# A change to a kernel

A Trainium2 kernel in raw Bass. Each change is traced through the code before it is run; then its result is given, and at the end why.

## The inputs

From the reference program:

~~~python
kernel_name = 'mk_sandwich_d1_jaxref_r8_7fdab2'
_drawn_inputs = setup_inputs
def setup_inputs(seed: int=0):
    np.random.seed(seed)
    _w = jnp.asarray
    def _L0_attn_setup():
        import jax, jax.numpy as jnp
        import numpy as np
        B, T, C, R = (8, 128, 128, 64)
        EPS = 1e-05
        key = jax.random.key(seed)
        ks = jax.random.split(key, 8)
        x = jax.random.normal(ks[0], (B, T, C), dtype=jnp.float32)
        W_attn = jax.random.normal(ks[1], (3 * C, C), dtype=jnp.float32) * 0.02
        W_proj = jax.random.normal(ks[2], (C, C), dtype=jnp.float32) * 0.02
        lora_attn_A = jax.random.normal(ks[3], (C, R), dtype=jnp.float32) * 0.02
        lora_attn_B = jax.random.normal(ks[4], (R, 3 * C), dtype=jnp.float32) * 0.02
        lora_proj_A = jax.random.normal(ks[5], (C, R), dtype=jnp.float32) * 0.02
        lora_proj_B = jax.random.normal(ks[6], (R, C), dtype=jnp.float32) * 0.02
        bn_gamma = jnp.ones((3 * C,), dtype=jnp.float32)
        bn_beta = jnp.zeros((3 * C,), dtype=jnp.float32)
        return {'x': x, 'W_attn': W_attn, 'W_proj': W_proj, 'lora_attn_A': lora_attn_A, 'lora_attn_B': lora_attn_B, 'lora_proj_A': lora_proj_A, 'lora_proj_B': lora_proj_B, 'bn_gamma': bn_gamma, 'bn_beta': bn_beta}
    _L0_attn_in = _L0_attn_setup()
    def _L0_ffn_setup():
        import jax, jax.numpy as jnp
        import numpy as np
        E = 16
        F_C = 2.0
        D = 128
        I = 4 * D
        IS = 2 * D
        B, S = (4, 128)
        key = jax.random.key(seed)
        ks = jax.random.split(key, 8)
        w = 0.02
        return {'hidden_states': jax.random.normal(ks[0], (B, S, D), dtype=jnp.float32), 'gate_w': jax.random.normal(ks[1], (E, D), dtype=jnp.float32) * w, 'Wg': jax.random.normal(ks[2], (E, I, D), dtype=jnp.float32) * w, 'Wu': jax.random.normal(ks[3], (E, I, D), dtype=jnp.float32) * w, 'Wd': jax.random.normal(ks[4], (E, D, I), dtype=jnp.float32) * w, 'Sg': jax.random.normal(ks[5], (IS, D), dtype=jnp.float32) * w, 'Su': jax.random.normal(ks[6], (IS, D), dtype=jnp.float32) * w, 'Sd': jax.random.normal(ks[7], (D, IS), dtype=jnp.float32) * w}
    _L0_ffn_in = _L0_ffn_setup()
    _d = {'L0_attn_x': _L0_attn_in['x'], 'L0_attn_W_attn': _L0_attn_in['W_attn'], 'L0_attn_W_proj': _L0_attn_in['W_proj'], 'L0_attn_lora_attn_A': _L0_attn_in['lora_attn_A'], 'L0_attn_lora_attn_B': _L0_attn_in['lora_attn_B'], 'L0_attn_lora_proj_A': _L0_attn_in['lora_proj_A'], 'L0_attn_lora_proj_B': _L0_attn_in['lora_proj_B'], 'L0_attn_bn_gamma': _L0_attn_in['bn_gamma'], 'L0_attn_bn_beta': _L0_attn_in['bn_beta'], 'L0_ffn_gate_w': _L0_ffn_in['gate_w'], 'L0_ffn_Wg': _L0_ffn_in['Wg'], 'L0_ffn_Wu': _L0_ffn_in['Wu'], 'L0_ffn_Wd': _L0_ffn_in['Wd'], 'L0_ffn_Sg': _L0_ffn_in['Sg'], 'L0_ffn_Su': _L0_ffn_in['Su'], 'L0_ffn_Sd': _L0_ffn_in['Sd']}
    _x0 = _d['L0_attn_x']
    _d['L0_attn_x'] = jax.random.normal(jax.random.fold_in(jax.random.key(seed), 1), (16, 256, 128), dtype=_x0.dtype)
    del _x0
    return _d
def setup_inputs(seed=0):
    import zlib
    import numpy as np
    out = dict(_drawn_inputs(seed))
    spreads = {'L0_attn_bn_gamma': (1.0, 0.2), 'L0_attn_bn_beta': (0.0, 0.1)}
    factors = {}
    for name, (base, spread) in spreads.items():
        noise = np.random.default_rng([zlib.crc32(name.encode()), seed]).standard_normal(out[name].shape)
        drawn = base * np.exp(spread * noise) if base else spread * noise
        out[name] = jnp.asarray(drawn.astype(out[name].dtype))
    for name, factor in factors.items():
        out[name] = (out[name] * factor).astype(out[name].dtype)
    return out
~~~

## The kernel

This version passes the check below. Parts that the changes do not touch are left out, as marked.

~~~python
from contextlib import ExitStack
import concourse.bass as bass
from concourse import mybir
F32 = mybir.dt.float32
BF16 = mybir.dt.bfloat16
F16 = mybir.dt.float16
I32 = mybir.dt.int32
ALU = mybir.AluOpType
ACT = mybir.ActivationFunctionType
AX = mybir.AxisListType.X
P = 128
EPS = 1e-5
MASKED = -1.0e30
ds = bass.ds
def pipeline(eng, body, steps, lo, hi, turn=2):
    for n in range(lo):
        body(n // turn, n % turn)
    with eng.Fori(lo // turn, hi // turn) as h:
        for k in range(turn):
            body(h, k)
    for n in range(hi, steps):
        body(n // turn, n % turn)
def stage(h, k, behind, count, turn=2):
    n = turn * h + k - behind
    if isinstance(n, int) and not 0 <= n < count:
        return None
    return n, h + (k - behind) // turn, (k - behind) % turn
def need(eng, semaphore, value):
    if not isinstance(value, int) or value > 0:
        eng.wait_ge(semaphore, value)
def build(nc, x, low_rank_in, attn_w_in, ffn_w_in, w_experts, out):
    TOK = x.shape[0]
    D = x.shape[1]
    NT = TOK // P
    B = TOK // 256
    R = low_rank_in.shape[0]
    E = w_experts.shape[0]
    CAP = TOK * 2 // E
    NS = CAP // P
    IC = w_experts.shape[2] // (3 * P)
    GU = 2 * IC * P
    SC = (ffn_w_in.shape[1] - E) // (3 * P)
    NG = TOK // 512
    NCH = TOK // P
    ROW = D + E
    DIGITS = 15
    FOUR_BIT = 21
    LEFT = (2 * DIGITS - 2 - FOUR_BIT) // 2 + 1
    UPPER = DIGITS - 8
    SIGNED = 3
    UP64 = 2.0 ** 64
    SCALE = float(D) ** -0.5
    W_UP = 64.0
    XB, OB, AHEAD = 4, 4, 4
    assert D == P and CAP == 512 and E * 8 == P and NCH * E == 512 and NG * 2 == DIGITS + 1
    table = nc.dram_tensor("token_table", [TOK, ROW], F32, kind="Internal").ap()
    SHARES = ((0, 1), (2, 3), (4, 5), (6, 7), (8, 9), (10, 11), (12, 14), (13, 15))
    NPL = len(SHARES)
    planes = [nc.dram_tensor(f"ffn_plane{m}", [TOK, D], F32, kind="Internal").ap() for m in range(NPL)]
    def plane_of(n):
        return [m for m in range(NPL) if n in SHARES[m]][0]
    def opens(n):
        return n == SHARES[plane_of(n)][0]
    def written_before(n):
        share = SHARES[plane_of(n)]
        return share[share.index(n) - 1]
    def closing(m):
        return SHARES[m][-1]
    with ExitStack() as ctx:
        def sb(name, shape, dt=F32):
            return ctx.enter_context(nc.sbuf_tensor(name, shape, dt))
        def sem(name):
            return ctx.enter_context(nc.semaphore(name))
        bank = [ctx.enter_context(nc.psum_tensor(f"bank{i}", [P, 512], F32)) for i in range(8)]
        x_sb = sb("x_sb", [P, NT, D])
        xT = sb("xT", [P, TOK])
# ... lines 77 to 80 left out
        before = sb("before", [P, P], F16)
# ... lines 82 to 150 left out
        sg, su = ffn_w[:, 0:SC * P], ffn_w[:, SC * P:2 * SC * P]
        sd = ffn_w[:, 2 * SC * P:3 * SC * P].rearrange("p (c d) -> p c d", d=D)
# ... lines 153 to 189 left out
        sgelu, sup = early[:, 0:SC, :], early[:, SC:2 * SC, :]
        shid = early[:, 2 * SC:4 * SC, :].rearrange("p (k c) n -> p k c n", k=2)
        hsum = xn[:, :, :, :].rearrange("p g i d -> p (g i d)")[:, 0:TOK].rearrange("p (t d) -> p t d", d=D)
# ... lines 193 to 203 left out
        hid = sb("hid", [P, 2, IC, CAP])
        eo = sb("eo", [P, OB, NS, D])
# ... lines 206 to 265 left out
        sh_gate_done = sem("sh_gate_done")
        sh_up_done = sem("sh_up_done")
        sh_gelu = sem("sh_gelu")
        sh_up = sem("sh_up")
        sh_hid = sem("sh_hid")
        sh_out_done = sem("sh_out_done")
        sh_out_copied = sem("sh_out_copied")
# ... lines 273 to 312 left out
        PER_MAX, PER_IDX = 2, 3
        PLACES = 4
        FIRST, PER = 12, 3
        SOFT = ((0, 3 * NT // 4), (3 * NT // 4, NT))
        SOFT_STEP = B + 3
        A_STEPS, A_LO, A_HI = B + 7, 8, B - 2
        def expert(n):
            return n if 0 <= n < E else None
        x_v = x.rearrange("(t q) d -> q t d", q=P)
        out_v = out.rearrange("(t q) d -> q t d", q=P)
        planes_v = [a.rearrange("(q t) d -> q t d", q=P) for a in planes]
        table_v = table.rearrange("(t q) r -> q t r", q=P)
        zeros = hid[:, 0, 0:2, :].rearrange("p c n -> p (c n)")
        LAST = ((0, 4), (4, 12), (12, 20), (20, 28), (28, 32))
        LAST_LOADS = ((0, 4), (4, 12), (12, 20), (20, 32))
        ON_POOL = (0, 2, 3, 6, 7, 10)
        def normed(g, i, width):
            return xn[:, ds(g, 1), i, 0:width].rearrange("p a d -> p (a d)")
        block = ctx.enter_context(nc.Block())
        @block.sync
        def _(sp):
            for g in range(NG):
                if g >= 4:
                    sp.wait_ge(x_loaded[g % 4], 16 * (g // 4))
                sp.dma_start(x_sb[:, 4 * g:4 * g + 4, :], x_v[:, 4 * g:4 * g + 4, :]).then_inc(x_loaded[g % 4], 16)
            for e in range(2):
# ... lines 339 to 341 left out
            def load_now(n, k):
                need(sp, vals_done, n - 1)
                sp.dma_start(xT_now[:, k, :], xT[:, ds(256 * n, 256)]).then_inc(xT_now_loaded[k], 16)
            def body(h, k):
                if s := stage(h, k, -1, B):
                    load_now(s[0], s[2])
                if s := stage(h, k, 4, B):
                    n, _, kk = s
                    sp.wait_ge(xr_ready, n + 1)
                    sp.dma_start(table_v[:, ds(2 * n, 2), 0:D], xr[:, kk, :, :]).then_inc(xr_stored[kk], 16)
                if s := stage(h, k, 5, B):
                    n, _, kk = s
                    sp.wait_ge(xrT_ready, n + 1)
                    sp.dma_start(xT[:, ds(256 * n, 256)], xrT[:, kk, :]).then_inc(xrT_kept[kk], 16)
            def zero(m, lo, hi):
                rows = planes[m].rearrange("(q r) d -> q (r d)", q=P).rearrange("q (b n) -> q b n", n=1024)
                sp.dma_start(rows[:, lo:hi, :], zeros.unsqueeze(1).to_broadcast([P, hi - lo, 1024])).then_inc(zeroed, 16)
            sp.wait_ge(xT_ready, NG)
            load_now(0, 0)
            pipeline(sp, body, A_STEPS, A_LO, A_HI)
# ... lines 362 to 371 left out
            def load_plane(m):
                n, k = closing(m), m % 2
                sp.wait_ge(scattered[n % OB], 16 * NS * (n // OB + 1))
                need(sp, plane_added, 4 * (m - 1))
                for seg in range(4):
                    t = slice(8 * seg, 8 * seg + 8)
                    sp.dma_start(arrived[k][:, t, :], planes_v[m][:, t, :]).then_inc(plane_loaded[k][seg], 16)
# ... lines 379 to 396 left out
            for g in range(NG):
# ... lines 398 to 400 left out
                sp.dma_start(out_v[:, 4 * g:4 * g + 4, :], x_sb[:, 4 * g:4 * g + 4, :]).then_inc(stored, 16)
            sp.wait_ge(stored, 16 * NG)
        @block.gpsimd
        def _(pool):
            done = [0]
            def step(ins):
                done[0] += 1
                ins.then_inc(consts_step, 1)
                pool.wait_ge(consts_step, done[0])
            def diagonal(tile, value, base, fill_where=ALU.not_equal):
                return nc.gpsimd.affine_select(out=tile, in_=tile, compare_op=fill_where, fill=value, base=base,
                                               pattern=[[-1, tile.shape[-1]]], channel_multiplier=1)
# ... lines 413 to 422 left out
            def first(h, k):
                if s := stage(h, k, 0, NG):
                    g = s[0]
                    pool.wait_ge(ln1_var, g + 1)
                    need(pool, ln1_done_act, 2 * (g - 1))
                    nc.gpsimd.tensor_tensor(rstd[:, k, :], veps[:, k, :], neg_half[:, 0:4],
                                            ALU.pow).then_inc(ln1_rstd, 1)
# ... lines 430 to 461 left out
            def body(h, k):
                if s := stage(h, k, 1, B):
# ... lines 464 to 467 left out
                    for j in range(2):
                        nc.gpsimd.tensor_scalar(eps_psum2[:, kk, j:j + 1], psums[:, kk, j:j + 1], psums[:, kk, j:j + 1], EPS,
                                                ALU.mult, ALU.mult).then_inc(psums_squared, 1)
                if s := stage(h, k, 4, B):
                    n, hh, kk = s
# ... lines 473 to 480 left out
                    nc.gpsimd.tensor_tensor(xr[:, kk, :, :], xr[:, kk, :, :],
                                            rstd2[:, 1 - kk, 2:4].unsqueeze(2).to_broadcast([P, 2, D]),
                                            ALU.mult).then_inc(xr_ready, 1)
                if s := stage(h, k, 2, B + 2):
                    n, _, kk = s
# ... lines 486 to 489 left out
                        pool.sem_inc(pool_waited, 1)
                        nc.gpsimd.tensor_tensor(veps2[:, kk, 0:2], square_sum[:, kk, :], eps_psum2[:, kk, :],
                                                ALU.add).then_inc(f_var, 1)
                        pool.wait_ge(f_var, n + 1)
                    pool.wait_ge(norm_var, n + 1)
                    need(pool, xr_ready, n - 2)
                    nc.gpsimd.tensor_tensor(rstd2[:, kk, :], veps2[:, kk, :], neg_half[:, 0:4],
                                            ALU.pow).then_inc(norm_pow, 1)
            pipeline(pool, body, A_STEPS, A_LO, A_HI)
            with pool.Fori(0, NG // 2) as h:
                for k in range(2):
                    g = 2 * h + k
                    for c in range(SC):
                        pool.wait_ge(sh_gelu, SC * g + c + 1)
                        pool.wait_ge(sh_up, SC * g + c + 1)
                        nc.gpsimd.tensor_tensor(shid[:, k, c, :], sgelu[:, c, :], sup[:, c, :],
                                                ALU.mult).then_inc(sh_hid, 1)
            def gather(n):
                k = n % XB
                pool.wait_ge(idx_step, PER_IDX * (n + 1))
                if n >= XB:
                    pool.wait_ge(xg_turned, n - XB + 1)
                    pool.wait_ge(kept, n - XB + 1)
                pool.sem_inc(pool_waited, 1)
                for t in range(NS):
                    nc.gpsimd.indirect_dma_start(
                        out=xg[:, k, t, :], out_offset=None, in_=table[:, :],
                        in_offset=bass.IndirectOffsetOnAxis(ap=idx[:, n, t:t + 1], axis=0)).then_inc(gathered[k], 16)
            def scatter(n):
# ... lines 519 to 529 left out
                for t in range(NS):
                    if n == E - 1:
                        pool.wait_ge(tail_scaled, t + 1)
                    nc.gpsimd.indirect_dma_start(
                        out=planes[plane_of(n)][:, :],
                        out_offset=bass.IndirectOffsetOnAxis(ap=place[:, n, t:t + 1], axis=0),
                        in_=eo[:, k, t, :], in_offset=None,
                        compute_op=ALU.bypass if opens(n) else ALU.add).then_inc(scattered[k], 16)
            for b in range(2):
                pool.wait_ge(xr_stored[b], 16 * (B // 2))
# ... lines 540 to 546 left out
            def last_shift(n):
                lo, hi = LAST[n]
                pool.wait_ge(fin_var, n + 1)
                nc.gpsimd.tensor_tensor(fin_rstd[:, lo:hi], fin_veps[:, lo:hi], neg_half[:, 0:hi - lo],
                                        ALU.pow).then_inc(fin_pow, 1)
                nc.gpsimd.tensor_scalar(fin_minus[:, lo:hi], fin_mv[:, lo:hi, 0], -1.0, None, ALU.mult).then_inc(fin_pow, 1)
                pool.wait_ge(fin_pow, 2 * n + 2)
                nc.gpsimd.tensor_tensor(fin_less[:, lo:hi], fin_minus[:, lo:hi], fin_rstd[:, lo:hi],
                                        ALU.mult).then_inc(fin_shift, 1)
            def last_adds(n):
                lo, hi = LAST[n]
                for p in range(lo // 2, hi // 2):
                    if p in ON_POOL:
                        pool.wait_ge(fin_normed, 2 * p + 2)
                        t = slice(2 * p, 2 * p + 2)
                        nc.gpsimd.tensor_tensor(x_sb[:, t, :], x_sb[:, t, :], hsum[:, t, :],
                                                ALU.add).then_inc(fin_ready_pool, 1)
# ... lines 564 to 568 left out
        def _(pe):
# ... lines 570 to 628 left out
            nc.tensor.matmul(bank[4][:, 0:1], wns[:, 1, :], bn[:, 7, 0:1], start=True, stop=True).then_inc(fold_pe, 1)
            pe.wait_ge(xT_ready, NG)
            pe.wait_ge(ffn_loaded, 16)
            def body(h, k):
# ... lines 633 to 695 left out
            def turn_queries(n):
                need(pe, z_copied, n)
                need(pe, xrT_ready, n - 6)
                nc.tensor.matmul(bank[0][:, 0:256], mix[:, :], xT[:, ds(256 * n, 256)],
                                 start=True, stop=True).then_inc(z_done, 1)
# ... lines 701 to 704 left out
            for p in range(2):
                pe.wait_ge(soft_dve[p], 5)
            for a in range(4):
                last = nc.tensor.transpose(bank[0][:, a * P:(a + 1) * P],
                                           score[:, 8 * a:8 * a + 8, :].rearrange("p t e -> p (t e)"), ident[:, :])
            last.then_inc(score_turned, 1)
            for b in range(2):
                pe.wait_ge(xrT_kept[b], 16 * (B // 2))
            pe.wait_ge(consts_ready, 2)
            def out_half(g, a):
                if a == 0:
                    pe.wait_ge(sh_hid, SC * (g + 1))
                    need(pe, sh_out_copied, g)
                for j in range(2 * a, 2 * a + 2):
                    for c in range(SC):
                        last = nc.tensor.matmul(bank[5][:, j * D:(j + 1) * D],
                                                shid[:, g % 2, c, j * P:(j + 1) * P], sd[:, c, :],
                                                start=c == 0, stop=c == SC - 1)
                if a == 1:
                    last.then_inc(sh_out_done, 1)
            def sum_counts(i):
                pe.wait_ge(counted, i + 1)
                if i >= SIGNED:
                    pe.wait_ge(counted_act, i - SIGNED + 1)
                nc.tensor.matmul(bank[6][:, 0:7], same_expert[:, :], count[:, :],
                                 start=True, stop=True).then_inc(counts_summed, 1)
            def shared(g):
                for c in range(SC):
                    if SC * g + c == DIGITS:
                        pe.wait_ge(rank_dve, 1)
                        nc.tensor.transpose(bank[0][:, 0:E], least_wide[0:E, :], ident[0:E, 0:E]).then_inc(rank_pe, 1)
                    if g < NG:
                        cols = slice(512 * g, 512 * g + 512)
                        need(pe, sh_gelu, SC * (g - 1) + c + 1)
                        nc.tensor.matmul(bank[1 + c][:, :], sg[:, c * P:(c + 1) * P], xT[:, cols],
                                         start=True, stop=True).then_inc(sh_gate_done, 1)
                        need(pe, sh_up, SC * (g - 1) + c + 1)
                        nc.tensor.matmul(bank[3 + c][:, :], su[:, c * P:(c + 1) * P], xT[:, cols],
                                         start=True, stop=True).then_inc(sh_up_done, 1)
                        if SC * g + c < DIGITS:
                            sum_counts(SC * g + c)
                    if g >= 1:
                        out_half(g - 1, c)
            for g in range(NG):
                shared(g)
            pe.wait_ge(rank_dve, 6)
            for i, a in enumerate((above_sum, equal_sum)):
                nc.tensor.matmul(bank[7][:, i * E:(i + 1) * E], before[:, :], a[:, :, 31], start=True, stop=True)
            nc.tensor.matmul(bank[7][:, 2 * E:3 * E], ones16[:, :], above_sum[:, :, 31],
                             start=True, stop=True).then_inc(rank_pe, 1)
            pe.wait_ge(rank_dve, 11)
            base_wide = chunk_base[:, :].unsqueeze(2).to_broadcast([P, E, 32])
            for i, a in enumerate((above_sum[:, :, :], equal_taken[:, :, :], base_wide)):
                last = nc.tensor.matmul(bank[0][:, :].rearrange("p (e j) -> p e j", j=32), differ[:, :], a,
                                        start=i == 0, stop=i == 2)
            last.then_inc(rank_pe, 1)
            for i, a in enumerate((above_sum[:, :, 31], equal_taken[:, :, 31], chunk_base[:, :])):
                last = nc.tensor.matmul(bank[6][:, 0:E], shift[:, :], a, start=i == 0, stop=i == 2)
            last.then_inc(rank_pe, 1)
            pe.wait_ge(rank_dve, 12)
            pe.wait_ge(rank_act, 1)
            def look_up(n):
                pe.wait_ge(started_ready, n + 1)
                if n >= 1:
                    pe.wait_ge(idx_step, PER_IDX * n)
                for t in range(NS):
                    last = nc.tensor.matmul(bank[0][:, t * 33:t * 33 + 33], started[:, n % 2, t * P:(t + 1) * P],
                                            rank_steps[:, n, :], start=True, stop=True)
                last.then_inc(looked_up, 1)
            def turn_tokens(n):
                k = n % XB
                pe.wait_ge(gathered[k], 16 * NS * (n // XB + 1))
                if n >= 1:
                    pe.wait_ge(xgT_lo_ready, n)
                for t in range(NS):
                    last = nc.tensor.transpose(bank[1][:, t * P:(t + 1) * P], xg[:, k, t, 0:D], ident[:, :])
                last.then_inc(xg_turned, 1)
            def product(dst, k, c):
                cols = slice(c * P, (c + 1) * P)
                nc.tensor.matmul(dst, w_gu_hi[:, k, cols], xgT_hi[:, k, :], start=True, stop=False)
                nc.tensor.matmul(dst, w_gu_hi[:, k, cols], xgT_lo[:, k, :], start=False, stop=False)
                return nc.tensor.matmul(dst, w_gu_lo[:, k, cols], xgT_hi[:, k, :], start=False, stop=True)
            def gate_up(n, c):
                if c == 0:
                    pe.wait_ge(gu_lo_ready, n + 1)
                    pe.wait_ge(gu_hi_ready, n + 1)
                    pe.wait_ge(xgT_hi_ready, n + 1)
                    pe.wait_ge(xgT_lo_ready, n + 1)
                need(pe, gelu_done, IC * n + c - 1)
                product(bank[2 + c % 2][:, :], n % 2, c).then_inc(gate_done, 1)
                need(pe, hid_done, IC * n + c - 1)
                product(bank[4 + c % 2][:, :], n % 2, IC + c).then_inc(up_done, 1)
# ... lines 797 to 802 left out
                for t in range(NS):
                    made = bank[2 + t][:, 0:D] if tail else bank[6 + k][:, t * D:(t + 1) * D]
                    for c in range(IC):
                        last = nc.tensor.matmul(made, hid[:, k, c, t * P:(t + 1) * P],
                                                w_down[:, k, c * P:(c + 1) * P], start=c == 0, stop=c == IC - 1)
                    if tail:
                        last.then_inc(tail_done, 1)
                if not tail:
                    last.then_inc(eo_done, 1)
            for n in range(AHEAD + 1):
                look_up(n)
            shared(NG)
            turn_tokens(0)
            for n in range(E + 1):
                if n < E:
                    gate_up(n, 0)
                if n >= 1:
                    down(n - 1)
                if n < E:
                    gate_up(n, 1)
                if n + 1 < E:
# ... lines 824 to 832 left out
            def sum_before(b):
                if b % 2 == 0:
                    pe.wait_ge(plane_added, 4 * (NPL - 2) + b // 2 + 1)
                nc.tensor.matmul(bank[b][:, :], ident[:, :], hsum[:, 4 * b:4 * b + 4, :], start=True, stop=False)
# ... lines 837 to 844 left out
        def _(act):
# ... lines 846 to 848 left out
            def prepare(part):
                if part == 0:
                    act.wait_ge(prep_pe, 2)
                    nc.scalar.activation(wm_raw[:, :], bank[3][:, 0:384], ACT.Copy).then_inc(prep_act, 1)
                    nc.scalar.activation(wmp[:, :], bank[4][:, 0:D], ACT.Copy).then_inc(prep_act, 1)
                elif part == 1:
                    act.wait_ge(prep_pe, 4)
                    nc.scalar.activation(wmT[:, :].rearrange("p (r k) -> p k r", k=3),
                                         bank[5][:, 0:384].rearrange("p (k r) -> p k r", k=3),
                                         ACT.Copy).then_inc(prep_act, 1)
                    nc.scalar.activation(wmpT[:, :], bank[6][:, 0:P], ACT.Copy).then_inc(prep_act, 1)
                else:
                    act.wait_ge(prep_pe, 6)
                    nc.scalar.activation(wn[:, :, :], bank[3][:, 0:384].rearrange("p (k r) -> p k r", k=3),
                                         ACT.Copy).then_inc(prep_act, 1)
                    nc.scalar.activation(p2T_raw[:, :], bank[4][:, 0:D], ACT.Copy).then_inc(prep_act, 1)
            def first_norm(h, k):
                if s := stage(h, k, 0, NG):
# ... lines 867 to 874 left out
                if s := stage(h, k, 1, NG):
                    g, _, kk = s
                    act.wait_ge(ln1_turned, g + 1)
                    nc.scalar.activation(xT[:, ds(512 * g, 512)], bank[kk][:, :], ACT.Copy).then_inc(xT_ready, 1)
                    if isinstance(g, int) and g < 2:
                        prepare(g + 1)
            pipeline(act, first_norm, NG + 1, 4, NG)
            def body(h, k):
                s0 = stage(h, k, 0, B)
                if s := stage(h, k, 1, B):
                    n, _, kk = s
                    act.wait_ge(probs_turned, n + 1)
                    need(act, f_done, n - 1)
                    nc.scalar.activation(probsT[:, kk, :], bank[3][:, 0:384], ACT.Copy).then_inc(probsT_ready, 1)
                if s := stage(h, k, -1, B):
                    copy_queries(s[0], s[2])
# ... lines 891 to 899 left out
                if s := stage(h, k, 5, B):
# ... lines 901 to 903 left out
                    need(act, xrT_kept[kk], 16 * hh)
                    nc.scalar.activation(xrT[:, kk, :], bank[0][:, 256:512], ACT.Copy).then_inc(xrT_ready, 1)
                if s := stage(h, k, 2, B):
                    n, _, kk = s
# ... lines 908 to 916 left out
            def soft_exponents(p):
                act.wait_ge(soft_dve[p], 2)
                lo, hi = SOFT[p]
                nc.scalar.activation(logit[:, lo:hi, :], logit[:, lo:hi, :], ACT.Exp).then_inc(soft_exp[p], 1)
            def copy_queries(n, k):
                act.wait_ge(z_done, n + 1)
                need(act, scores_done, n - 1)
                nc.scalar.activation(zT[:, k, :], bank[0][:, 0:256], ACT.Identity,
                                     bias=mix_bias[:, 0:1]).then_inc(z_copied, 1)
# ... lines 926 to 929 left out
            act.wait_ge(score_turned, 1)
            nc.scalar.activation(by_expert[:, :], bank[0][:, :], ACT.Copy).then_inc(by_expert_ready, 1)
            def count_signs(i):
                k = i % 2
                act.wait_ge(search_step, FIRST + PER * i)
                nc.scalar.activation(below[:, :], cand[:, k, 3:4].bitcast(F32), ACT.Copy, scale=UP64).then_inc(below_ready, 1)
                act.wait_ge(below_ready, i - SIGNED + 1)
                nc.scalar.activation(signs[:, :], by_expert[:, :], ACT.Sign, bias=below[:, 0:1],
                                     scale=UP64 * (1.0 - 2.0 ** -24), accum_out=count[:, 2:3]).then_inc(counted_act, 1)
            def shared(g):
                if g < NG:
                    for c in range(SC):
                        if SIGNED <= SC * g + c < DIGITS:
                            count_signs(SC * g + c)
                        act.wait_ge(sh_gate_done, SC * g + c + 1)
                        need(act, sh_hid, SC * (g - 1) + c + 1)
                        nc.scalar.activation(sgelu[:, c, :], bank[1 + c][:, :], ACT.Gelu).then_inc(sh_gelu, 1)
                        act.wait_ge(sh_up_done, SC * g + c + 1)
                        nc.scalar.activation(sup[:, c, :], bank[3 + c][:, :], ACT.Copy).then_inc(sh_up, 1)
                if g >= 1:
                    act.wait_ge(sh_out_done, g)
                    nc.scalar.activation(hsum[:, 4 * (g - 1):4 * g, :], bank[5][:, :].rearrange("p (j d) -> p j d", d=D),
                                         ACT.Copy).then_inc(sh_out_copied, 1)
            for g in range(NG):
                shared(g)
            def weights_hi(n):
                k = n % 2
                act.wait_ge(gu_loaded[k], 16 * (n // 2 + 1))
                need(act, up_done, IC * (n - 1))
                nc.scalar.activation(w_gu_hi[:, k, :], w_gu[:, k, :], ACT.Copy, scale=W_UP).then_inc(gu_hi_ready, 1)
            def tokens_hi(n):
                act.wait_ge(xg_turned, n + 1)
                need(act, up_done, IC * (n - 1))
                nc.scalar.activation(xgT_hi[:, n % 2, :], bank[1][:, :], ACT.Copy).then_inc(xgT_hi_ready, 1)
            def gelus(n, c):
                act.wait_ge(gate_done, IC * n + c + 1)
                need(act, hid_done, IC * n + c - 1)
                nc.scalar.activation(gelu[:, c % 2, :], bank[2 + c % 2][:, :], ACT.Gelu,
                                     scale=1.0 / W_UP).then_inc(gelu_done, 1)
            weights_hi(0)
            act.wait_ge(rank_pe, 3)
            nc.scalar.activation(rank_steps[:, :, 0:32], bank[0][:, :].rearrange("p (e j) -> p e j", j=32),
                                 ACT.Copy).then_inc(rank_act, 1)
            shared(NG)
            tokens_hi(0)
            for n in range(E):
                gelus(n, 0)
                if n + 1 < E:
                    weights_hi(n + 1)
                gelus(n, 1)
                if n + 1 < E:
                    tokens_hi(n + 1)
                gelus(n, 2)
                gelus(n, 3)
# ... lines 984 to 989 left out
        def _(dve):
# ... lines 991 to 994 left out
            def stats(h, j, k):
# ... lines 996 to 1007 left out
                dve.wait_ge(ln1_step, 2 + LN1 * (g + 1))
                nc.vector.tensor_scalar(veps[:, k, :], mv[:, k, :, 1], EPS, None, ALU.add).then_inc(ln1_var, 1)
                if before_this:
                    shift_and_norm(g - 1, 1 - k, 1)
            def shift_and_norm(g, k, i):
                if i == 0:
                    dve.wait_ge(ln1_rstd, g + 1)
                    need(dve, ln1_done_act, 2 * (g - 1))
                    nc.vector.scalar_tensor_tensor(out=shiftm[:, k, :], in0=mv[:, k, :, 0], scalar=-1.0,
                                                   in1=rstd[:, k, :], op0=ALU.mult, op1=ALU.mult).then_inc(ln1_shift, 1)
                nc.vector.tensor_scalar(normed(g, i, D), x_sb[:, ds(4 * g + i, 1), :].rearrange("p a d -> p (a d)"),
                                        mv[:, k, i, 0:1], rstd[:, k, i:i + 1], ALU.subtract,
                                        ALU.mult).then_inc(ln1_done, 1)
            for g in range(4):
                stats(0, g, g % 2)
# ... lines 1023 to 1028 left out
            nc.vector.scalar_tensor_tensor(out=p2T[:, :], in0=p2T_mean[:, :].to_broadcast([P, D]), scalar=-1.0 / D,
                                           in1=p2T_raw[:, :], op0=ALU.mult, op1=ALU.add).then_inc(fold_mean, 1)
            for i in range(2):
                shift_and_norm(NG - 1, (NG - 1) % 2, i)
            dve.wait_ge(moments_done, 1)
            nc.vector.tensor_scalar(gram[:, :], bank[2][:, 0:D + 1], 1.0 / TOK, None, ALU.mult).then_inc(fold_dve, 1)
            dve.wait_ge(fold_pe, 1)
            dve.wait_ge(prep_act, 6)
            nc.vector.tensor_tensor(wgram[:, :], bank[3][:, 0:384], wmT[:, :], ALU.mult).then_inc(fold_dve, 1)
            dve.wait_ge(fold_pe, 2)
            nc.vector.tensor_copy(bn[:, 0, :], bank[4][:, 0:3]).then_inc(fold_dve, 1)
            dve.wait_ge(fold_dve, 3)
            nc.vector.tensor_tensor(bn[:, 1, :], bn[:, 0, :], bn[:, 0, :], ALU.mult).then_inc(fold_dve, 1)
            dve.wait_ge(fold_pe, 3)
            dve.wait_ge(fold_dve, 4)
# ... lines 1044 to 1046 left out
            dve.wait_ge(fold_pow, 1)
            nc.vector.tensor_tensor(bn[:, 5, :], bn[:, 4, :], gamma[:, :], ALU.mult).then_inc(fold_dve, 1)
            dve.wait_ge(fold_dve, 7)
            for j in range(2):
                nc.vector.tensor_scalar(wns[:, j, :], wn[:, j, :], bn[:, 5, j:j + 1], None, ALU.mult).then_inc(fold_dve, 1)
            nc.vector.tensor_tensor(bn[:, 6, :], bn[:, 0, :], bn[:, 5, :], ALU.mult).then_inc(fold_dve, 1)
            nc.vector.tensor_scalar(wns[:, 2, :], wn[:, 2, :], bn[:, 5, 2:3], None, ALU.mult).then_inc(fold_dve, 1)
            dve.wait_ge(fold_dve, 10)
            nc.vector.tensor_tensor(bn[:, 7, :], beta[:, :], bn[:, 6, :], ALU.subtract).then_inc(fold_dve, 1)
            dve.wait_ge(fold_dve, 12)
            nc.vector.tensor_copy(bv_wide[:, :], bn[:, 7, 2:3].to_broadcast([P, P])).then_inc(fold_dve, 1)
            dve.wait_ge(fold_pe, 4)
            nc.vector.tensor_scalar(mix[:, :], bank[3][:, 0:D], -SCALE, None, ALU.mult).then_inc(fold_dve, 1)
            dve.wait_ge(fold_pe, 6)
            nc.vector.tensor_scalar(mix_bias[:, :], bank[4][:, 0:1], -SCALE, None, ALU.mult).then_inc(fold_dve, 1)
            nc.vector.tensor_copy(outw[:, 0, :], bank[5][:, 0:D]).then_inc(fold_dve, 1)
            dve.wait_ge(fold_pe, 7)
            nc.vector.tensor_copy(outw[:, 1, :], bank[6][:, 0:D]).then_inc(fold_dve, 1)
            dve.wait_ge(fold_dve, 17)
            def body(h, k):
# ... lines 1067 to 1081 left out
                if s := stage(h, k, 3, B):
                    n, _, kk = s
                    dve.wait_ge(norm_pow, n + 1)
                    for j in range(2):
                        xt = x_sb[:, ds(2 * n + j, 1), :].rearrange("p a d -> p (a d)")
                        nc.vector.scalar_tensor_tensor(out=xt, in0=bank[5 + kk][:, j * D:(j + 1) * D],
                                                       scalar=rstd2[:, kk, j:j + 1],
                                                       in1=xt, op0=ALU.mult, op1=ALU.add).then_inc(x2_ready, 1)
                    for j in range(2):
                        dve.wait_ge(x2_ready, 2 * n + 1 + j)
# ... lines 1092 to 1109 left out
            def soft_less_max(p):
                lo, hi = SOFT[p]
                dve.wait_ge(logits_done, hi // 2)
                lg = bank[(7, 1)[p]][:, 0:(hi - lo) * E].rearrange("p (t e) -> p t e", e=E)
                nc.vector.tensor_reduce(rmax[:, lo:hi], lg, AX, ALU.max).then_inc(soft_dve[p], 1)
                dve.wait_ge(soft_dve[p], 1)
                nc.vector.tensor_tensor(logit[:, lo:hi, :], lg, rmax[:, lo:hi].unsqueeze(2).to_broadcast([P, hi - lo, E]),
                                        ALU.subtract).then_inc(soft_dve[p], 1)
            def soft_divide(p):
                lo, hi = SOFT[p]
                dve.wait_ge(soft_exp[p], 1)
                nc.vector.tensor_reduce(rsum[:, lo:hi], logit[:, lo:hi, :], AX, ALU.add).then_inc(soft_dve[p], 1)
                dve.wait_ge(soft_dve[p], 3)
                nc.vector.reciprocal(rinv[:, lo:hi], rsum[:, lo:hi]).then_inc(soft_dve[p], 1)
                dve.wait_ge(soft_dve[p], 4)
                nc.vector.tensor_tensor(score[:, lo:hi, :], logit[:, lo:hi, :],
                                        rinv[:, lo:hi].unsqueeze(2).to_broadcast([P, hi - lo, E]),
                                        ALU.mult).then_inc(soft_dve[p], 1)
# ... lines 1128 to 1195 left out
                def flat(a):
                    return a[:, :, :].rearrange("p e j -> p (e j)")
# ... lines 1198 to 1218 left out
            def start_slots(n):
                if n >= 2:
                    dve.wait_ge(looked_up, n - 1)
                nc.vector.tensor_scalar(started[:, n % 2, :], slot_row[:, :], first_rank[:, n:n + 1], None,
                                        ALU.is_ge).then_inc(started_ready, 1)
            def index(n):
                dve.wait_ge(looked_up, n + 1)
                lk = bank[0][:, 0:NS * 33].rearrange("p (t j) -> p t j", j=33)
                nc.vector.tensor_tensor(passed[:, :, :], lk[:, :, 0:32], slot_col[:, :, :], ALU.is_le).then_inc(idx_step, 1)
                dve.wait_ge(idx_step, PER_IDX * n + 1)
                nc.vector.tensor_reduce(passed_sum[:, :], passed[:, :, :], AX, ALU.add).then_inc(idx_step, 1)
                dve.wait_ge(idx_step, PER_IDX * n + 2)
                nc.vector.scalar_tensor_tensor(out=idx[:, n, :], in0=lk[:, :, 32], scalar=32.0, in1=passed_sum[:, :],
                                               op0=ALU.mult, op1=ALU.add).then_inc(idx_step, 1)
            def places(b):
                of = slice(PLACES * b, PLACES * (b + 1))
                dve.wait_ge(idx_step, PER_IDX * PLACES * (b + 1))
                nc.vector.tensor_scalar(low_part[:, of, :], idx[:, of, :], P - 1, 5, ALU.bitwise_and,
                                        ALU.logical_shift_left).then_inc(place_step, 1)
                dve.wait_ge(place_step, b + 1)
                nc.vector.scalar_tensor_tensor(out=place[:, of, :], in0=idx[:, of, :], scalar=7, in1=low_part[:, of, :],
                                               op0=ALU.logical_shift_right, op1=ALU.bitwise_or).then_inc(places_ready, 1)
            def add_plane(m, seg):
                t = slice(8 * seg, 8 * seg + 8)
                dve.wait_ge(plane_loaded[m % 2][seg], 16 * (m // 2 + 1))
                if m >= 1:
                    dve.wait_ge(plane_added, 4 * (m - 1) + seg + 1)
                nc.vector.tensor_tensor(hsum[:, t, :], hsum[:, t, :], arrived[m % 2][:, t, :],
                                        ALU.add).then_inc(plane_added, 1)
            def keep_scores(n):
                dve.wait_ge(gathered[n % XB], 16 * NS * (n // XB + 1))
                nc.vector.tensor_scalar(weight[:, n, :].unsqueeze(2), xg[:, n % XB, :, D + n:D + n + 1], 1.0 / W_UP, None,
                                        ALU.mult).then_inc(kept, 1)
            def weights_lo(n):
                k = n % 2
                dve.wait_ge(gu_hi_ready, n + 1)
                need(dve, up_done, IC * (n - 1))
                nc.vector.scalar_tensor_tensor(out=w_gu_lo[:, k, :], in0=w_gu[:, k, :], scalar=W_UP,
                                               in1=w_gu_hi[:, k, :], op0=ALU.mult,
                                               op1=ALU.subtract).then_inc(gu_lo_ready, 1)
            def tokens_lo(n):
                k = n % 2
                dve.wait_ge(xgT_hi_ready, n + 1)
                need(dve, up_done, IC * (n - 1))
                nc.vector.tensor_tensor(xgT_lo[:, k, :], bank[1][:, :], xgT_hi[:, k, :],
                                        ALU.subtract).then_inc(xgT_lo_ready, 1)
# ... lines 1265 to 1279 left out
            def hidden(n, c):
                if c == 0:
                    need(dve, eo_done, n - 1)
                dve.wait_ge(gelu_done, IC * n + c + 1)
                dve.wait_ge(up_done, IC * n + c + 1)
                nc.vector.tensor_tensor(hid[:, n % 2, c, :], gelu[:, c % 2, :], bank[4 + c % 2][:, :],
                                        ALU.mult).then_inc(hid_done, 1)
# ... lines 1287 to 1296 left out
            ADD_AFTER = 6
            ADDS = {}
# ... lines 1299 to 1336 left out
            def last_stats(n):
                lo, hi = LAST[n]
                for i in range(lo, hi):
                    if i % 4 == 0:
                        dve.wait_ge(summed, i // 4 + 1)
                    nc.vector.bn_stats(fin_stat[:, i, :], bank[i // 4][:, i % 4 * D:i % 4 * D + D]).then_inc(fin_step, 1)
            def last_var(n):
                lo, hi = LAST[n]
                dve.wait_ge(fin_step, lo + hi)
                for i in range(lo, hi):
                    nc.vector.bn_aggr(fin_mv[:, i, :], fin_stat[:, i, :]).then_inc(fin_step, 1)
                dve.wait_ge(fin_step, 2 * hi)
                nc.vector.tensor_scalar(fin_veps[:, lo:hi], fin_mv[:, lo:hi, 1], EPS, None, ALU.add).then_inc(fin_var, 1)
            def last_add(n):
                lo, hi = LAST[n]
                for p in range(lo // 2, hi // 2):
                    if p not in ON_POOL:
                        dve.wait_ge(fin_normed, 2 * p + 2)
                        t = slice(2 * p, 2 * p + 2)
                        nc.vector.tensor_tensor(x_sb[:, t, :], x_sb[:, t, :], hsum[:, t, :],
                                                ALU.add).then_inc(fin_ready_dve, 1)
# ... lines 1358 to 1364 left out
def kernel(**inputs):
# ... lines 1366 to 1385 left out
    args = {k: nc.dram_tensor(f"in_{k}", v.shape, mybir.dt.from_np(v.dtype), kind="ExternalInput").ap()
            for k, v in arrays.items()}
    out = nc.dram_tensor("out", (x.shape[0] * x.shape[1], d), F32, kind="ExternalOutput").ap()
# ... lines 1389 to 1392 left out
~~~

## The check

Each version is built for the chip and then run in the instruction-level simulator with its race detector on. The run must end, and the outputs must be finite and agree with the reference within bounds. A version can fail by a data race, a semaphore race, a deadlock, NaN or inf, wrong values, a read of memory that it has not written, or a refusal by the build. The simulator fills memory that was never written with NaN and refuses most reads of bytes that still belong to an earlier tile.

## Change 1, to the kernel above

~~~diff
--- before.py
+++ after.py
@@ -326,6 +326,15 @@
         LAST = ((0, 4), (4, 12), (12, 20), (20, 28), (28, 32))
         LAST_LOADS = ((0, 4), (4, 12), (12, 20), (20, 32))
         ON_POOL = (0, 2, 3, 6, 7, 10)
+        KEPT = 3
+        halves_k = [shid[:, k, :, :] for k in range(2)]
+        halves_hid = [hid[:, 0, 2:4, :], hid[:, 1, 0:2, :], hid[:, 1, 2:4, :]]
+        halves_eo = [eo[:, 2 * k:2 * k + 2, :, :].rearrange("p k t d -> p k (t d)") for k in range(2)]
+        shid_of = (halves_k[0], halves_k[1], halves_hid[0], halves_hid[1], halves_hid[2], halves_eo[0], halves_eo[1],
+                   halves_k[0])
+        OUT_BANK = (5, 7, 5, 1, 2, 3, 4, 5)
+        def quarter_of(step):
+            return ((step - 4) // 4, step % 4) if 4 <= step < 4 + 4 * KEPT else None
         def normed(g, i, width):
             return xn[:, ds(g, 1), i, 0:width].rearrange("p a d -> p (a d)")
         block = ctx.enter_context(nc.Block())
@@ -496,14 +505,12 @@
                     nc.gpsimd.tensor_tensor(rstd2[:, kk, :], veps2[:, kk, :], neg_half[:, 0:4],
                                             ALU.pow).then_inc(norm_pow, 1)
             pipeline(pool, body, A_STEPS, A_LO, A_HI)
-            with pool.Fori(0, NG // 2) as h:
-                for k in range(2):
-                    g = 2 * h + k
-                    for c in range(SC):
-                        pool.wait_ge(sh_gelu, SC * g + c + 1)
-                        pool.wait_ge(sh_up, SC * g + c + 1)
-                        nc.gpsimd.tensor_tensor(shid[:, k, c, :], sgelu[:, c, :], sup[:, c, :],
-                                                ALU.mult).then_inc(sh_hid, 1)
+            for g in range(NG):
+                for c in range(SC):
+                    pool.wait_ge(sh_gelu, SC * g + c + 1)
+                    pool.wait_ge(sh_up, SC * g + c + 1)
+                    nc.gpsimd.tensor_tensor(shid_of[g][:, c, :], sgelu[:, c, :], sup[:, c, :],
+                                            ALU.mult).then_inc(sh_hid, 1)
             def gather(n):
                 k = n % XB
                 pool.wait_ge(idx_step, PER_IDX * (n + 1))
@@ -711,17 +718,19 @@
             for b in range(2):
                 pe.wait_ge(xrT_kept[b], 16 * (B // 2))
             pe.wait_ge(consts_ready, 2)
-            def out_half(g, a):
-                if a == 0:
-                    pe.wait_ge(sh_hid, SC * (g + 1))
-                    need(pe, sh_out_copied, g)
-                for j in range(2 * a, 2 * a + 2):
-                    for c in range(SC):
-                        last = nc.tensor.matmul(bank[5][:, j * D:(j + 1) * D],
-                                                shid[:, g % 2, c, j * P:(j + 1) * P], sd[:, c, :],
-                                                start=c == 0, stop=c == SC - 1)
-                if a == 1:
+            def out_quarter(g, j):
+                pe.wait_ge(sh_hid, SC * (g + 1))
+                if j == 0 and KEPT > g >= 2:
+                    pe.wait_ge(sh_out_copied, g - 1)
+                for c in range(SC):
+                    last = nc.tensor.matmul(bank[OUT_BANK[g]][:, j * D:(j + 1) * D],
+                                            shid_of[g][:, c, j * P:(j + 1) * P], sd[:, c, :],
+                                            start=c == 0, stop=c == SC - 1)
+                if j == 3:
                     last.then_inc(sh_out_done, 1)
+            def out_quarters(g, lo, hi):
+                for j in range(lo, hi):
+                    out_quarter(g, j)
             def sum_counts(i):
                 pe.wait_ge(counted, i + 1)
                 if i >= SIGNED:
@@ -733,25 +742,29 @@
                     if SC * g + c == DIGITS:
                         pe.wait_ge(rank_dve, 1)
                         nc.tensor.transpose(bank[0][:, 0:E], least_wide[0:E, :], ident[0:E, 0:E]).then_inc(rank_pe, 1)
-                    if g < NG:
-                        cols = slice(512 * g, 512 * g + 512)
-                        need(pe, sh_gelu, SC * (g - 1) + c + 1)
-                        nc.tensor.matmul(bank[1 + c][:, :], sg[:, c * P:(c + 1) * P], xT[:, cols],
-                                         start=True, stop=True).then_inc(sh_gate_done, 1)
-                        need(pe, sh_up, SC * (g - 1) + c + 1)
-                        nc.tensor.matmul(bank[3 + c][:, :], su[:, c * P:(c + 1) * P], xT[:, cols],
-                                         start=True, stop=True).then_inc(sh_up_done, 1)
-                        if SC * g + c < DIGITS:
-                            sum_counts(SC * g + c)
-                    if g >= 1:
-                        out_half(g - 1, c)
+                    cols = slice(512 * g, 512 * g + 512)
+                    need(pe, sh_gelu, SC * (g - 1) + c + 1)
+                    nc.tensor.matmul(bank[1 + c][:, :], sg[:, c * P:(c + 1) * P], xT[:, cols],
+                                     start=True, stop=True).then_inc(sh_gate_done, 1)
+                    need(pe, sh_up, SC * (g - 1) + c + 1)
+                    nc.tensor.matmul(bank[3 + c][:, :], su[:, c * P:(c + 1) * P], xT[:, cols],
+                                     start=True, stop=True).then_inc(sh_up_done, 1)
+                    if SC * g + c < DIGITS:
+                        sum_counts(SC * g + c)
+                    if q := quarter_of(SC * g + c):
+                        out_quarter(*q)
             for g in range(NG):
                 shared(g)
+            pe.wait_ge(sh_gelu, SC * NG - 1)
+            out_quarters(3, 0, 4)
             pe.wait_ge(rank_dve, 6)
+            pe.wait_ge(sh_out_copied, 2)
             for i, a in enumerate((above_sum, equal_sum)):
                 nc.tensor.matmul(bank[7][:, i * E:(i + 1) * E], before[:, :], a[:, :, 31], start=True, stop=True)
             nc.tensor.matmul(bank[7][:, 2 * E:3 * E], ones16[:, :], above_sum[:, :, 31],
                              start=True, stop=True).then_inc(rank_pe, 1)
+            pe.wait_ge(sh_gelu, SC * NG)
+            out_quarters(4, 0, 2)
             pe.wait_ge(rank_dve, 11)
             base_wide = chunk_base[:, :].unsqueeze(2).to_broadcast([P, E, 32])
             for i, a in enumerate((above_sum[:, :, :], equal_taken[:, :, :], base_wide)):
@@ -809,9 +822,18 @@
                         last.then_inc(tail_done, 1)
                 if not tail:
                     last.then_inc(eo_done, 1)
-            for n in range(AHEAD + 1):
-                look_up(n)
-            shared(NG)
+            look_up(0)
+            out_quarters(4, 2, 4)
+            look_up(1)
+            pe.wait_ge(sh_up, SC * NG)
+            out_quarters(5, 0, 4)
+            look_up(2)
+            out_quarters(6, 0, 4)
+            look_up(3)
+            pe.wait_ge(sh_out_copied, KEPT)
+            out_quarters(7, 0, 4)
+            look_up(4)
+            pe.wait_ge(sh_out_copied, NG)
             turn_tokens(0)
             for n in range(E + 1):
                 if n < E:
@@ -937,21 +959,24 @@
                 nc.scalar.activation(signs[:, :], by_expert[:, :], ACT.Sign, bias=below[:, 0:1],
                                      scale=UP64 * (1.0 - 2.0 ** -24), accum_out=count[:, 2:3]).then_inc(counted_act, 1)
             def shared(g):
-                if g < NG:
-                    for c in range(SC):
-                        if SIGNED <= SC * g + c < DIGITS:
-                            count_signs(SC * g + c)
-                        act.wait_ge(sh_gate_done, SC * g + c + 1)
-                        need(act, sh_hid, SC * (g - 1) + c + 1)
-                        nc.scalar.activation(sgelu[:, c, :], bank[1 + c][:, :], ACT.Gelu).then_inc(sh_gelu, 1)
-                        act.wait_ge(sh_up_done, SC * g + c + 1)
-                        nc.scalar.activation(sup[:, c, :], bank[3 + c][:, :], ACT.Copy).then_inc(sh_up, 1)
-                if g >= 1:
-                    act.wait_ge(sh_out_done, g)
-                    nc.scalar.activation(hsum[:, 4 * (g - 1):4 * g, :], bank[5][:, :].rearrange("p (j d) -> p j d", d=D),
-                                         ACT.Copy).then_inc(sh_out_copied, 1)
+                for c in range(SC):
+                    if SIGNED <= SC * g + c < DIGITS:
+                        count_signs(SC * g + c)
+                    act.wait_ge(sh_gate_done, SC * g + c + 1)
+                    need(act, sh_hid, SC * (g - 1) + c + 1)
+                    nc.scalar.activation(sgelu[:, c, :], bank[1 + c][:, :], ACT.Gelu).then_inc(sh_gelu, 1)
+                    act.wait_ge(sh_up_done, SC * g + c + 1)
+                    nc.scalar.activation(sup[:, c, :], bank[3 + c][:, :], ACT.Copy).then_inc(sh_up, 1)
+                    if (q := quarter_of(SC * g + c - 1)) and q[1] == 3:
+                        keep_out(q[0])
+            def keep_out(g):
+                act.wait_ge(sh_out_done, g + 1)
+                nc.scalar.activation(hsum[:, 4 * g:4 * g + 4, :],
+                                     bank[OUT_BANK[g]][:, :].rearrange("p (j d) -> p j d", d=D),
+                                     ACT.Copy).then_inc(sh_out_copied, 1)
             for g in range(NG):
                 shared(g)
+            keep_out(KEPT - 1)
             def weights_hi(n):
                 k = n % 2
                 act.wait_ge(gu_loaded[k], 16 * (n // 2 + 1))
@@ -967,10 +992,13 @@
                 nc.scalar.activation(gelu[:, c % 2, :], bank[2 + c % 2][:, :], ACT.Gelu,
                                      scale=1.0 / W_UP).then_inc(gelu_done, 1)
             weights_hi(0)
+            keep_out(KEPT)
             act.wait_ge(rank_pe, 3)
             nc.scalar.activation(rank_steps[:, :, 0:32], bank[0][:, :].rearrange("p (e j) -> p e j", j=32),
                                  ACT.Copy).then_inc(rank_act, 1)
             shared(NG)
+            for g in range(KEPT + 1, NG):
+                keep_out(g)
             tokens_hi(0)
             for n in range(E):
                 gelus(n, 0)
~~~

### Trace

1. The diff, hunk by hunk.
   - Constants: `KEPT = 3`, views `halves_k`, `halves_hid`, `halves_eo`, tuple `shid_of` (8 entries), `OUT_BANK = (5, 7, 5, 1, 2, 3, 4, 5)`, and `quarter_of(step)`.
   - Pool: the `Fori` over groups becomes a static loop that writes `shid_of[g]` and increments `sh_hid`.
   - PE: `out_half` becomes `out_quarter`/`out_quarters`, with output to `bank[OUT_BANK[g]]`.
   - PE `shared`: loses `if g < NG` and calls `out_quarter` on `quarter_of`. Groups 3 and 4 (first half) are placed around the rank matmuls, with new waits on `sh_gelu` and `sh_out_copied`.
   - PE: the `look_up` loop and `shared(NG)` are replaced by interleaved look-ups and groups 4 to 7, then `pe.wait_ge(sh_out_copied, NG)`.
   - Activation `shared`: loses `if g < NG` and the copy of bank 5. `keep_out` is new, and `keep_out(KEPT - 1)` follows the loop.
   - Activation tail: `keep_out(KEPT)` is added after `weights_hi(0)`, and a loop of `keep_out` follows the `shared(NG)` line, which is unmarked context.

2. Sizes. `NG * 2 == DIGITS + 1` gives NG = 8. TOK is 4096, E is 16, NS is 4, and SC is 2 because IS is 256. `shid` views are [P, 2, 512]. `hid[:, 0, 2:4, :]` is [P, 2, 512], with CAP 512. `eo[:, 0:2, :, :]` regrouped is [P, 2, 4*128], also 512 wide. Nothing new is allocated, and SBUF operands are legal for Pool and as the stationary operand.

3. Is each scratch view free when Pool writes it? `zeros` is `hid[:, 0, 0:2, :]`, which none of `halves_hid` touches. `hid` is next written by DVE `hidden(0, 0)`, which waits `up_done`. Its producer, `gate_up`, follows every `out_quarters` call on PE, and the Trainium skill states that matmuls start and complete in program order. `eo` is filled from `down` results by left-out lines, later still. On the printed lines the new homes are safe.

4. `shid_of[7]` reuses `halves_k[0]`, read by group 0. Pool's write for group 7, c = 0 waits `sh_gelu` >= 15. That Gelu waits `sh_gate_done` >= 15, incremented by the gate matmul of step 14. Group 0's quarters are issued at steps 4 to 7, before it in PE order. The reuse is ordered.

5. `quarter_of` by hand: step 4 gives (0, 0), step 7 gives (0, 3), step 8 gives (1, 0), step 12 gives (2, 0), step 15 gives (2, 3). At step 4, `sh_hid` >= 2 concerns group 0 only, finished from steps 0 and 1. Group 2 reuses bank 5: at j = 0 PE waits `sh_out_copied` >= 1. Activation calls `keep_out(0)` when `SC * g + c - 1` is 7, at step 8, after PE's step 7 raised `sh_out_done` to 1. PE at step 12 needs only that copy, so there is no cycle there.

6. Bank reuse after the loop. Group 3 goes into bank 1, whose last gate read is g = 7, c = 0, counted as `sh_gelu` 15: PE waits `SC * NG - 1` = 15. Group 4 goes into bank 2, read by the 16th Gelu: PE waits 16. Groups 5 and 6 go into banks 3 and 4 after `sh_up` >= 16. The rank products in bank 7 wait `sh_out_copied` >= 2, after `keep_out(1)`. Group 7 in bank 5 waits `sh_out_copied` >= 3. Each quarter has its own 128 columns, and a completed quarter accumulates no further, so the next `start` clearing the bank's bits does no harm.

7. Does every Activation step in the main loop have a producer? For g = 0 to 7, PE emits 16 gate and 16 up matmuls, so `sh_gate_done` and `sh_up_done` each end at 16. Activation's step 15 waits for 16 on both. `keep_out(2)` waits `sh_out_done` >= 3, raised at PE step 15; `sh_out_copied` becomes 3. `keep_out(3)` waits 4, raised by `out_quarters(3, 0, 4)`; `sh_out_copied` becomes 4. Then `rank_pe` >= 3 and `rank_act`, which depend on PE and DVE work issued earlier.

8. What does the remaining `shared(NG)` on Activation now do? In the old body, g = 8 skipped the `if g < NG` branch and ran only the copy under `if g >= 1`. The new body has no guard. With g = 8, c = 0: `SC * g + c` is 16, not below DIGITS, so `count_signs` is skipped. Then `act.wait_ge(sh_gate_done, SC * g + c + 1)` becomes a wait for 17.

9. Could something still raise `sh_gate_done` to 17? The printed increment is in PE `shared`, called only by `for g in range(NG): shared(g)`. The PE line `shared(NG)` carries a minus in the diff. Sixteen increments is therefore the total. The semaphore's name appears in no other printed instruction, and the left-out sections concern other stages.

   The hunk header `-967,10 +992,13` agrees: ten old lines including `shared(NG)`, plus exactly three added lines, so the call does stay.

10. Effect on the other engines. Activation stops at that wait, ahead of `for g in range(KEPT + 1, NG): keep_out(g)`. `sh_out_copied` stays at 4. PE passes `look_up(0)`, groups 4 to 7 and `look_up(4)`: group 7 needs only 3 copies. PE then stops at `pe.wait_ge(sh_out_copied, NG)`, a wait for 8. `turn_tokens(0)` never issues, so `xg_turned` stays 0, and Pool and DVE stop for lack of expert work. No engine can release Activation.

11. Could the build refuse it first? `keep_out` is defined before any call, bank indices stay within 0 to 7, and `sgelu[:, c, :]` uses c of 0 and 1. Waiting for 17 is an ordinary operand. Steps 3 to 6 showed no race ahead of the stop.

12. Weighing: the new buffers and banks close on their waits. The leftover Activation call to an unguarded `shared(8)` asks for a seventeenth gate matmul that PE no longer has, nor ever had. This is met on every schedule, before any output is stored. The forecast is a hang.

Verdict before the run: it deadlocks (chance of passing: 3 in 100).

### Result

The version deadlocked.

~~~text
DeadlockException: Deadlock detected!
simulate(): machine quiescent with 7 timeline(s) still parked — deadlock:
  The program has branches, so an instruction said to be still to come may never run.
  Core 0: ACT is stuck at I-3853 (EventSemaphore, just before kernel.py:967): sh_gate_done (Sem168) is 16 and must be >= 17. Everything found on this core that adds to it has run; PE I-2111 (Matmult, kernel.py:747) is the last in program order.
  Core 0: SP is stuck at I-222 (EventSemaphore, just before kernel.py:392): gu_hi_ready (Sem196) is 1 and must be >= 2. ACT I-3877 (Activation, kernel.py:984) would add 1, but comes 13 instructions after I-3853, where ACT is stuck; 14 more instructions would add to it.
  Core 0: PE is stuck at I-2225 (EventSemaphore, just before kernel.py:793): sh_out_copied (Sem174) is 4 and must be >= 8. ACT I-3858 (Activation, kernel.py:974) would add 1, but comes 3 instructions after I-3853, where ACT is stuck; 4 more instructions would add to it.
  Core 0: PL is stuck at I-930 (EventSemaphore, just before kernel.py:522): xg_turned (Sem205) is 0 and must be >= 1. PE I-2229 (Matmult, kernel.py:793) would add 1, but comes 4 instructions after I-2225, where PE is stuck; 15 more instructions would add to it.
  Core 0: DVE is stuck at I-4971 (TensorTensor, kernel.py:1291): xgT_hi_ready (Sem206) is 0 and must be >= 1. ACT I-3873 (Activation, kernel.py:988) would add 1, but comes 11 instructions after I-3853, where ACT is stuck; 15 more instructions would add to it.
~~~

## Trying a fix

Steps 8 to 10 found this fault. ACT's parked wait, `sh_gate_done` 16 against 17, is step 8's leftover `shared(NG)`; PE's `sh_out_copied` 4 against 8 is step 10's consequence. The call has no work left, since `keep_out` now covers every group, so it must go.

~~~diff
--- before.py
+++ after.py
@@ -997,5 +997,4 @@
             nc.scalar.activation(rank_steps[:, :, 0:32], bank[0][:, :].rearrange("p (e j) -> p e j", j=32),
                                  ACT.Copy).then_inc(rank_act, 1)
-            shared(NG)
             for g in range(KEPT + 1, NG):
                 keep_out(g)
~~~

Activation now goes from `rank_act` to `keep_out(4)` through `keep_out(7)`. PE raises `sh_out_done` to 8 before its wait for `sh_out_copied` 8, and the eight copies meet that wait, so no cycle remains. The expert stage was never reached, so a left-out user of `hid` or `eo` could still conflict with the new scratch views. The printed orderings cover their known users, which makes a pass likely. Chance of passing: 90 in 100.

The patched version passed the check.

The run confirms that the patch cures the fault: all eight groups are copied and the expert stage ends without a race on `hid` or `eo`, which settles the forecast's doubt about left-out users in the simulator; the patched version was not run on a chip. It adds no order and gives up no part of the change. No other printed call passes a group of 8 to either `shared`.

## Why change 1 failed

The rule that decides the case is that a semaphore wait needs as many increments as it asks for; it follows from the code's counts. A chip would hang too (not run): the Trainium skill, in Debugging Trainium Hangs, lists unsatisfiable semaphore waits as a cause of hangs.

The trace in hindsight. The forecast was right, and steps 8 and 9 decided it. Step 10's consequences agree with the message. Step 9's "the left-out sections concern other stages" was a guess about unseen lines; the message settles it for this semaphore by stating that everything found that adds to it has run. Step 3's remark on when `eo` is filled also rested on left-out lines. The scratch views of step 3 and the bank reuse of step 6 fit the patched version, which ran to the end with no race reported.

To carry over. When a helper loses a bound guard such as `if g < NG`, list every remaining call on each engine and compare the values awaited at the out-of-range argument with the increments that exist.
